# A change to a kernel

A Trainium2 kernel in raw Bass. Each change is traced through the code before it is run; then its result is given, and at the end why.

## The inputs

From the reference program:

~~~python
kernel_name = 'mk_metaformer_d1_conv_nchw768_r4_6ead0f'
~~~

The reference program's inputs, by name, type and shape:

~~~text
x: float32 [8, 192, 16, 16]
L0_conv_Wq: float32 [192, 192]
L0_conv_Wk: float32 [192, 192]
L0_conv_Wv: float32 [192, 192]
L0_conv_Wo_w: float32 [192, 192]
L0_conv_Wo_b: float32 [192]
L0_conv_rel_pos_bias: float32 [12, 225]
L0_conv_rel_coords: int32 [64, 64]
L0_ffn_Ws: float32 [192, 9]
L0_ffn_bs: float32 [9]
L0_ffn_W1: float32 [9, 192, 768]
L0_ffn_b1: float32 [9, 768]
L0_ffn_W2: float32 [9, 768, 192]
L0_ffn_b2: float32 [9, 192]
~~~

## The kernel

This version passes the check below. Parts that the changes do not touch are left out, as marked.

~~~python
from contextlib import ExitStack
import concourse.bass as bass
from concourse import mybir
F32 = mybir.dt.float32
F16 = mybir.dt.float16
I32 = mybir.dt.int32
U32 = mybir.dt.uint32
ALU = mybir.AluOpType
ACT = mybir.ActivationFunctionType
AX = mybir.AxisListType.X
B, C, IMG = 8, 192, 16
WS, NH = 8, 12
HD = C // NH
L = WS * WS
T = 128
NT = B * IMG * IMG // T
TPI = IMG * IMG // T
CH = 96
NE, FF = 9, 768
NF = FF // 128
# ... lines 21 to 25 left out
GW = HG * L
HEAD_GROUPS = (0, 2, 1)
NP = NH // 2
# ... lines 29 to 31 left out
SF = 64.0
S_SCALE = 1.0 / float(HD) ** 0.5
LC = C - 128
TAIL = 128 - LC
HW = C + LC
XW = HW + C + TAIL
ONE = HW + C
KB = LC + 2
DRAIN = 5
GROUP = 4
ROUTE_STEP = 2 * GROUP + 3
# ... lines 43 to 48 stand in the diff
X_HI, X_MIX, X_LO, X_BIAS = range(4)
PACKED = ((HI, X_HI, 128), (LO, X_HI, 128), (HI, X_LO, 128), (MIX, X_MIX, 128), (BIAS, X_BIAS, KB))
def packed_transposes(pe, bank, rows, ident16):
# ... lines 52 to 58 left out
def build(nc, x, Wq, Wk, Wv, Wo_w, Wo_b, rpb, rel, Ws, bs, W1, b1, W2, b2, out):
    xs = nc.dram_tensor("sorted_tokens", (NE * REG, XW), F16, kind="Internal").ap()
    ys = nc.dram_tensor("sorted_outputs", (NR * T, C), F32, kind="Internal").ap()
    b1_rows = nc.dram_tensor("b1_rows", (2, NE, FF), F16, kind="Internal").ap()
    bias_by_head = nc.dram_tensor("bias_by_head", (NH, L, L), F32, kind="Internal").ap()
    with ExitStack() as whole:
        def sbw(name, shape, dt):
            return whole.enter_context(nc.sbuf_tensor(name, shape, dt))
        def sem(name):
            return whole.enter_context(nc.semaphore(name))
# ... lines 69 to 71 left out
        w1s = sbw("w1s", [128, NE, 4, FF], F16)
        w1stage = sbw("w1stage", [128, 2, FF], F32)
        w2stage = sbw("w2stage", [128, NF, C], F32)
# ... lines 75 to 77 left out
        w2s = sbw("w2s", [128, NE, 2, NF, C], F16)
# ... lines 79 to 100 left out
        stage_1 = attention(nc, locals())
        stage_2 = experts(nc, locals(), stage_1)
        fused(nc, stage_1, stage_2, whole)
def fused(nc, stage_1, stage_2, whole):
    block = whole.enter_context(nc.Block())
    @block.sync
    def _(sp):
        pads, tiles = stage_2["sync"](sp)
        stage_1["sync"](sp, pads)
        tiles()
    @block.gpsimd
    def _(pool):
        stage_1["gpsimd"](pool)
        stage_2["gpsimd"](pool)
    @block.scalar
    def _(act):
        tile = stage_2["scalar"](act)
# ... lines 118 to 131 stand in the diff
        stage_1["tensor"](pe, hidden, outputs, counts)
        for n in range(DRAIN, LAST_TILE_STEP):
            tile(n)
def attention(nc, g):
    (ident, ident16, ones16, w1s, w2s,  x2, xhl, xhT, lg, tri, ltm, eio, kio, jio, xs) = (
        g[n] for n in ("ident", "ident16", "ones16", "w1s", "w2s", "x2", "xhl", "xhT",
# ... lines 138 to 140 left out
    b2s, pid, w1stage, w2stage = (g[n] for n in ("b2s", "pid", "w1stage", "w2stage"))
# ... lines 142 to 148 left out
    SB = 3
    HP = 32
    LG = L // 4
    with ExitStack() as ctx:
# ... lines 153 to 156 left out
        def sem(name):
            return g["whole"].enter_context(nc.semaphore(name))
# ... lines 159 to 162 left out
        ka = sb("ka", [128, 2, 2, HG, L], F32)
        kc = sb("kc", [RG, 2, 2, HG, L], F32)
        v2 = sb("v2", [128, VB, 2, NP, 2, VW], F32)
        sc = sb("sc", [128, SB, NH * L], F32)
        pT = sb("pT", [128, 2, NP, T], F32)
        on = sb("on", [128, C], F32)
        oT = sb("oT", [CH + 1, 2, T], F32)
        xhf = sb("xhf", [128, C], F32)
        bias = sb("bias", [128, NH * L], F32)
# ... lines 172 to 182 left out
        mx = sb("mx", [128, 2, NH], F32)
# ... lines 184 to 191 left out
        b1stage = room[0:NE, 1024:1024 + FF]
        B1_TILE = 8
        b1hl = xhT[0:NE, B1_TILE:, :, :].rearrange("p t b n -> p (t b n)")[:, 0:2 * FF].rearrange(
            "p (a f) -> p a f", a=2)
        w2flat = w2s[:, :, :, :, :].rearrange("p e a f c -> p (e a f c)")
        per_e = 2 * NF * C
        hot = w2flat[0:TH, HOT_E * per_e:HOT_E * per_e + 2 * L * L].rearrange("p (k l m) -> p k l m", k=2, l=L)
        away = sc[:, :, :].rearrange("p s c -> p (s c)").bitcast(F16)[:, 0:2 * HL * L].rearrange(
            "p (i c) -> p i c", i=2)
        bias_rows = pT[:, :, :, :].rearrange("p s n q -> p (s n q)")[:, 0:2 * 8 * L].rearrange(
# ... lines 202 to 230 left out
        ohc_ready = sem("ohc_ready")
        hot_ready = sem("hot_ready")
        bias_mm = sem("bias_mm")
        bias_kept = sem("bias_kept")
        bias_stored = sem("bias_stored")
        away_ready = sem("away_ready")
# ... lines 237 to 243 stand in the diff
        b1_parked = sem("b1_parked")
        b1_stored = sem("b1_stored")
        w1_lo = sem("w1_lo")
        w1_tail = sem("w1_tail")
        w2_hi = sem("w2_hi")
        w2_lo = sem("w2_lo")
# ... lines 250 to 261 left out
        kbd_ready = sem("kbd_ready")
        v_kept = [sem("v_kept0"), sem("v_kept1")]
        s_mm = sem("s_mm")
        s_biased = sem("s_biased")
        s_max = sem("s_max")
        s_sub = sem("s_sub")
        p_ready = sem("p_ready")
        pT_mm = [sem("pT_mm0"), sem("pT_mm1")]
        pT_kept = [sem("pT_kept0"), sem("pT_kept1")]
        pv_mm = sem("pv_mm")
        rden_ready = sem("rden_ready")
        o_norm = sem("o_norm")
# ... lines 274 to 293 left out
        scattered = sem("scattered")
        PE_PROGRAM = (("x_to_tokens", 0), ("project_values", 1), ("weights_to_keys_1", 4),
                      ("output_projection", 5), ("xh_to_channels", 7), ("project", 1), ("scores", 2),
                      ("attend", 4), ("ranks", 0), ("parked_outputs", DRAIN_STEP + 1), ("logits", 7), ("normed_to_channels", 0),
# ... lines 298 to 304 stand in the diff
        DVE_PROGRAM = (("statistics_1", 0), ("keep_values_1", 1), ("weightsT_1", 4),
                       ("residual", 5), ("xh", 6), ("normed", 0), ("head_blocks", 1), ("add_bias", 2),
                       ("normalise", 4), ("slots", 0), ("keep_logits", 7), ("row_max", 2),
# ... lines 308 to 311 left out
        QUARTERS = 4 * LATE_E
# ... lines 313 to 315 left out
        def values(h):
            return p_v[h * L:(h + 1) * L, 0:C].rearrange("p (w n d) -> p w n d", w=2, n=NP)
        def score_cols(place):
            return slice(place * GW, (place + 1) * GW)
        def stages(step, program, functions, split):
            by_name = {f.__name__: f for f in functions}
            quarter = 2 * (step - FIRST_SPLIT)
            for name, lag in program:
# ... lines 324 to 327 left out
                elif name in ROUTING:
                    group, rest = divmod(step - ROUTE_STEP + (name == "choose"), GROUP)
                    if rest == 0 and 0 <= group < NT // GROUP:
                        by_name[name](group)
                elif 0 <= step - lag < NT:
                    by_name[name](step - lag)
        def ahead(stage, t, other):
            names = [name for name, _ in PE_PROGRAM]
            lags = dict(PE_PROGRAM)
            n = t + lags[stage] - lags[other] + (names.index(other) < names.index(stage))
            return max(0, min(n, NT))
        def sync_part(sp, pads):
            def packed(stage, weights, loaded):
                sp.dma_start(stage[:, HI, :], weights[0:128]).then_inc(loaded, 16)
                for half in range(2):
                    sp.dma_start(stage[half * LC:(half + 1) * LC, MIX, :], weights[128:C]).then_inc(loaded, 16)
# ... lines 344 to 358 left out
            def copy_tail(e):
                sp.dma_start(w1s[0:LC, e, BIAS, :], w1s[0:LC, e, MIX, :]).then_inc(w1_tail, 16)
# ... lines 361 to 369 left out
            sp.dma_start(woT[CH:CH + 1, 0, :], Wo_b.unsqueeze(0)).then_inc(small_loaded, 16)
            sp.wait_ge(dve_consts, 3)
            packed(wsr, Ws, small_loaded)
            sp.dma_start(wsr[0:LC, BIAS, :], Ws[128:C]).then_inc(small_loaded, 16)
            for place in (LC, LC + 1):
                sp.dma_start(wsr[place:place + 1, BIAS, :], bs.unsqueeze(0)).then_inc(small_loaded, 16)
# ... lines 376 to 378 left out
            def weight_halves(e, k):
                c = slice(k * FF // 2, (k + 1) * FF // 2)
                r = slice(k * NF // 2, (k + 1) * NF // 2)
                if e >= 1:
                    sp.wait_ge(w1_lo, 2 * (e - 1) + k + 1)
                sp.dma_start(w1stage[:, HI, c], W1[e, 0:128, c]).then_inc(w1_loaded[k], 16)
# ... lines 385 to 387 left out
                if e >= 1:
                    sp.wait_ge(w2_lo, 2 * (e - 1) + k + 1)
                sp.dma_start(w2stage[:, r, :], W2[e].rearrange("(f p) c -> p f c", p=128)[:, r, :]
                             ).then_inc(w2_loaded[k], 16)
            for e in range(NE):
# ... lines 393 to 400 left out
                if e == 0:
# ... lines 402 to 405 left out
                    for half in range(2):
                        sp.dma_start(w1s[LC + half:LC + half + 1, :, BIAS, :], b1_rows[half:half + 1, :, :]
                                     ).then_inc(b1_stored, 16)
            pads()
            sp.wait_ge(w1_hi, 2 * NE)
            copy_tail(NE - 1)
            sp.wait_ge(w1_tail, 16 * NE)
# ... lines 413 to 415 left out
            sp.wait_ge(b1_stored, 16 * 2)
        def gpsimd_part(pool):
# ... lines 418 to 448 left out
            pool.memset(ltm[:, :, 0:1], 0.0).then_inc(consts0, 1)
            pool.wait_ge(consts0, 18)
# ... lines 451 to 456 stand in the diff
                                   ALU.subtract).then_inc(s_sub, 1)
            def inverse_deviation(t, ln, eps, ready, shifted, done):
# ... lines 459 to 462 left out
                pool.tensor_tensor(r, r, minus_half[:, :], ALU.pow).then_inc(done, 1)
# ... lines 464 to 471 left out
            def xh_low(t):
                pool.wait_ge(xh_hi, t + 1)
                pool.tensor_tensor(xhl[:, t, HW:HW + C], xhf[:, :], xhl[:, t, 0:C], ALU.subtract
                                   ).then_inc(xh_lo, 1)
            def split_low(e, k):
                if k < 2:
                    pool.wait_ge(w1_hi, 2 * e + k + 1)
                    c = slice(k * FF // 2, (k + 1) * FF // 2)
                    pool.tensor_tensor(w1s[:, e, LO, c], w1stage[:, HI, c], w1s[:, e, HI, c], ALU.subtract
                                       ).then_inc(w1_low0, 1)
                    pool.wait_ge(w1_low0, 2 * e + k + 1)
                    if issued:
                        pool.wait_ge(scattered, 16 * len(issued))
                    mix = w1s[LC:128, e, MIX, c]
                    pool.tensor_tensor(mix, w1stage[LC:128, MIX, c], mix, ALU.subtract).then_inc(w1_lo, 1)
                    pool.wait_ge(w1_lo, 2 * e + k + 1)
                else:
                    r = slice((k - 2) * NF // 2, (k - 1) * NF // 2)
# ... lines 490 to 518 stand in the diff
                pool.indirect_dma_start(out=xs, out_offset=bass.IndirectOffsetOnAxis(ap=slot[:, t:t + 1], axis=0),
                                        in_=xhl[:, t, :], in_offset=None
                                        ).then_inc(scattered, 16)
                issued.append(t)
            def zero_rows(experts):
                for e in experts:
                    pool.memset(w1s[LC:128, e, BIAS, :], 0.0).then_inc(w1_zeroed, 1)
                pool.wait_ge(w1_zeroed, experts[-1] + 1)
            for step in range(STEPS):
                if step == 2:
# ... lines 529 to 540 stand in the diff
                act.dma_start(watt[:, m, :, :],
                              mats[m].rearrange("(r o) c -> o r c", r=2)).then_inc(watt_loaded[m // 2], 16)
            def keep_weights(matrices):
# ... lines 544 to 553 left out
            def keep_table():
                act.wait_ge(dve_consts, 4)
                act.wait_ge(tab_mm, 1)
                act.activation(tab16[:, :, 0, 0:NH], p_n[0:TH, 0:2 * NH].rearrange("p (k h) -> p k h", k=2), ACT.Copy
                               ).then_inc(small_hi, 1)
            def small_weights():
                act.wait_ge(small_loaded, 16 * 10)
                act.activation(ws16[:, HI:BIAS + 1, :], wsr[:, :, :], ACT.Copy, scale=SF).then_inc(small_hi, 1)
                act.activation(b2s[:, :], b2stage[:, :], ACT.Copy, scale=SF).then_inc(small_hi, 1)
                act.activation(b1hl[:, 0, :], b1stage, ACT.Copy, scale=SF).then_inc(small_hi, 1)
# ... lines 564 to 588 left out
            def keep_values_0(t):
                act.wait_ge(v_mm, t + 1)
                if t >= VB:
                    act.wait_ge(pv_mm, t - VB + 1)
                if t == 0:
                    act.wait_ge(dve_consts, 11)
                act.activation(v2[0:L, t % VB, :, :, 0, 0:HD], values(0), ACT.Copy).then_inc(v_kept[0], 1)
            def exponentials(t):
                act.wait_ge(s_sub, t + 1)
                act.activation(sc[:, t % SB, :], sc[:, t % SB, :], ACT.Exp).then_inc(p_ready, 1)
            def weightsT_0(t):
                act.wait_ge(pT_mm[0], t + 1)
                if t >= 2:
# ... lines 602 to 608 stand in the diff
                act.activation(oT[0:CH, :, :], p_n[0:CH, 0:2 * T].rearrange("p (k n) -> p k n", k=2),
                               ACT.Copy).then_inc(oT_ready, 1)
            def xh_high(t):
# ... lines 612 to 614 left out
            def keep_xhT(t):
                act.wait_ge(xhT_mm, t + 1)
                if t == B1_TILE:
                    act.wait_ge(b1_stored, 16 * 2)
                act.activation(xhT[:, t, :, :], p_n[:, 0:2 * T].bitcast(F16).rearrange("p (b n) -> p b n", b=4),
                               ACT.Copy).then_inc(xhT_ready, 1)
            def split_high(e, k):
                if k < 2:
                    act.wait_ge(w1_loaded[k], 16 * 3 * (e + 1))
                    c = slice(k * FF // 2, (k + 1) * FF // 2)
                    act.activation(w1stage[:, :, c], w1stage[:, :, c], ACT.Copy, scale=SF).then_inc(w1_scaled, 1)
                    act.wait_ge(w1_scaled, 2 * e + k + 1)
                    act.activation(w1s[:, e, HI:MIX + 1, c], w1stage[:, :, c], ACT.Copy).then_inc(w1_hi, 1)
                else:
# ... lines 629 to 632 left out
                    r = slice((k - 2) * NF // 2, (k - 1) * NF // 2)
                    act.activation(w2stage[:, r, :], w2stage[:, r, :], ACT.Copy, scale=SF).then_inc(w2_scaled, 1)
                    act.wait_ge(w2_scaled, 2 * e + k - 1)
                    act.activation(w2s[:, e, 0, r, :], w2stage[:, r, :], ACT.Copy).then_inc(w2_hi, 1)
            def late_high(part, k):
                if part == 2:
                    act.wait_ge(w2_loaded[k], 16 * (LATE_E + 1))
                    c = slice(k * NF // 2, (k + 1) * NF // 2)
                    act.activation(w2s[:, LATE_E, 0, c, :], w2stage[:, c, :], ACT.Copy, scale=SF).then_inc(w2_hi, 1)
                else:
                    act.wait_ge(w1_loaded[k], 16 * 3 * (LATE_E + 1))
                    c = slice(k * FF // 2, (k + 1) * FF // 2)
                    act.activation(w1s[:, LATE_E, HI:MIX + 1, c], w1stage[:, :, c], ACT.Copy, scale=SF
                                   ).then_inc(w1_hi, 1)
# ... lines 647 to 658 left out
            for step in range(2, STEPS):
                if step == 2:
                    small_weights()
# ... lines 662 to 670 stand in the diff
            dve.memset(wsr[LC:128, BIAS, :], 0.0).then_inc(dve_consts, 1)
            dve.memset(b2stage[:, :], 0.0).then_inc(dve_consts, 1)
            dve.memset(tab16[:, :, :, :], 0.0).then_inc(dve_consts, 1)
# ... lines 674 to 685 left out
            def table_low():
                dve.wait_ge(small_hi, 1)
                dve.tensor_tensor(tab16[:, :, 1, 0:NH], p_n[0:TH, 0:2 * NH].rearrange("p (k h) -> p k h", k=2),
                                  tab16[:, :, 0, 0:NH], ALU.subtract).then_inc(small_lo, 1)
            def small_weights():
                dve.wait_ge(small_hi, 4)
                dve.wait_ge(consts, 1)
                for lo, src, hi in (
                        (ws16[:, LO, :], wsr[:, HI, :], ws16[:, HI, :]),
                        (ws16[LC:128, MIX, :], wsr[LC:128, MIX, :], ws16[LC:128, MIX, :]),
                        (ws16[LC:LC + 1, BIAS, :], wsr[LC:LC + 1, BIAS, :], ws16[LC:LC + 1, BIAS, :]),
                        (b2s[ER:2 * ER, :], b2stage[ER:2 * ER, :], b2s[ER:2 * ER, :]),
                        (b1hl[:, 1, :], b1stage, b1hl[:, 0, :])):
                    dve.scalar_tensor_tensor(out=lo, in0=src, scalar=SF, in1=hi, op0=ALU.mult,
                                             op1=ALU.subtract).then_inc(small_lo, 1)
# ... lines 701 to 706 left out
                dve.tensor_scalar(base16[0:1, :], eio[0:1, :], float(REG), None, ALU.mult).then_inc(route_consts, 1)
                dve.wait_ge(pid_ready, 1)
                dve.tensor_scalar(ohc[:, :], pid[:, 0:1].to_broadcast([128, T]), 0.0, None, ALU.is_equal
                                  ).then_inc(ohc_ready, 1)
# ... lines 711 to 725 left out
            def normed(t):
# ... lines 727 to 729 left out
                dve.scalar_tensor_tensor(out=xn[:, :], in0=x2[:, t, :], scalar=mv[:, 0, t % 2, 0:1],
                                         in1=rstd[:, 0, t % 2:t % 2 + 1].to_broadcast([128, C]),
                                         op0=ALU.subtract, op1=ALU.mult).then_inc(xn_ready, 1)
# ... lines 733 to 737 left out
            def head_blocks(t):
# ... lines 739 to 742 left out
                for dst, keys in ((ka, p_qk[:, 2 * T:3 * T]), (kc, p_qk[RG:2 * RG, T:2 * T])):
                    rows = 128 if dst is ka else RG
                    shape = [rows, 2, HG, L]
                    blk = dve.tensor_tensor(
                        dst[:, t % 2, :, :, :],
                        keys.rearrange("p (w m) -> p w m", w=2).unsqueeze(2).to_broadcast(shape),
                        mask[128 - rows:128, :].unsqueeze(1).unsqueeze(3).to_broadcast(shape), ALU.mult)
                blk.then_inc(kbd_ready, 1)
            def keep_values_1(t):
# ... lines 752 to 756 left out
                dve.tensor_copy(v2[L:2 * L, t % VB, :, :, 1, 0:HD], values(1)).then_inc(v_kept[1], 1)
            def add_bias(t):
# ... lines 759 to 761 left out
                if t >= SB:
                    dve.wait_ge(pT_mm[0], t - SB + 1)
                    dve.wait_ge(pT_mm[1], t - SB + 1)
                dve.scalar_tensor_tensor(out=sc[:, t % SB, :], in0=p_s[:, 0:NH * L], scalar=S_SCALE,
                                         in1=bias[:, :], op0=ALU.mult, op1=ALU.add).then_inc(s_biased, 1)
            def row_max(t):
# ... lines 768 to 775 stand in the diff
                    dve.wait_ge(pv_mm, t - 1)
                dve.tensor_copy(pT[:, t % 2, 3:6, :], p_t[1][:, 0:3 * T].rearrange("p (n q) -> p n q", n=3)
                                ).then_inc(pT_kept[1], 1)
            def normalise(t):
                dve.wait_ge(pv_mm, t + 1)
                heads = p_v[:, 0:NH * VW].rearrange("p (h d) -> p h d", h=NH)
# ... lines 782 to 787 left out
                dve.tensor_tensor(on[:, :].rearrange("p (h d) -> p h d", h=NH), heads[:, :, 0:HD],
                                  rden[:, :].unsqueeze(2).to_broadcast([128, NH, HD]), ALU.mult).then_inc(o_norm, 1)
            def residual(t):
                dve.wait_ge(wo_mm, t + 1)
                dve.scalar_tensor_tensor(out=x2[:, t, :], in0=p_x[:, 0:C], scalar=1.0, in1=x2[:, t, :],
                                         op0=ALU.mult, op1=ALU.add).then_inc(x2_ready, 1)
# ... lines 794 to 797 left out
            def xh(t):
# ... lines 799 to 802 left out
                dve.scalar_tensor_tensor(out=xhf[:, :], in0=x2[:, t, :], scalar=mv[:, 1, t % 2, 0:1],
                                         in1=rstd[:, 1, t % 2:t % 2 + 1].to_broadcast([128, C]),
                                         op0=ALU.subtract, op1=ALU.mult).then_inc(xh_ready, 1)
            def keep_logits(t):
                dve.wait_ge(lg_mm, t + 1)
                dve.tensor_scalar(lg[:, t, :], p_x[:, 0:NE], 1.0 / SF, None, ALU.mult).then_inc(lg_kept, 1)
# ... lines 809 to 813 left out
            def of_group(group):
                return slice(group * GROUP, (group + 1) * GROUP)
            def by_expert(column):
                return column.unsqueeze(2).to_broadcast([128, GROUP, NE])
            def over_tiles(row):
                return row.unsqueeze(1).to_broadcast([128, GROUP, NE])
            def choose(group):
# ... lines 821 to 824 left out
                link(dve.tensor_reduce(top, lg[:, ts, :], AX, ALU.max))
                link(dve.tensor_tensor(lg[:, ts, :], lg[:, ts, :], by_expert(top), ALU.subtract))
                link(dve.scalar_tensor_tensor(out=cand[:, ts, :], in0=lg[:, ts, :], scalar=0.0,
                                              in1=over_tiles(eio9[:, :]), op0=ALU.is_ge, op1=ALU.mult))
                link(dve.tensor_reduce(expert, cand[:, ts, :], AX, ALU.min))
                dve.tensor_tensor(oh[:, ts, :], over_tiles(eio9[:, :]), by_expert(expert), ALU.is_equal
                                  ).then_inc(oh_ready, 1)
            def slots(group):
# ... lines 833 to 835 left out
                link(dve.tensor_tensor(cand[:, ts, :],
                                       p_x[:, RANK:RANK + GROUP * NE].rearrange("p (t e) -> p t e", e=NE),
# ... lines 838 to 843 stand in the diff
            table_low()
            one_hots(0)
# ... lines 846 to 854 left out
            for step in range(2, STEPS):
                if step == 2:
                    small_weights()
                stages(step, DVE_PROGRAM, (statistics_1, normed, head_blocks, keep_values_1, add_bias, row_max,
# ... lines 859 to 864 stand in the diff
                if i == 1:
                    pe.wait_ge(away_ready, 1)
# ... lines 867 to 869 left out
                for h in range(2):
                    for l in range(16):
                        row = i * HL + 16 * h + l
                        bank = p_s[0:TH, l * L:(l + 1) * L] if h == 0 else p_t[l // 8][0:TH, (l % 8) * L:(l % 8 + 1) * L]
                        mm = pe.matmul(bank, ident16[0:L, row:row + 1].to_broadcast([L, TH]), idx16, start=True,
# ... lines 875 to 888 left out
            def transpose_table():
                pe.wait_ge(tab_loaded, 16 * 3)
                for k in range(2):
                    mm = pe.transpose(p_n[0:TH, k * NH:(k + 1) * NH], tab[:, k * TH:(k + 1) * TH],
                                      ident[0:NH, 0:NH])
# ... lines 894 to 908 left out
            def bank_read(stage, t, readers):
# ... lines 910 to 1020 left out
            def ranks(group):
# ... lines 1022 to 1029 left out
                for t in range(group * GROUP):
                    pe.matmul(bank, ones16[:, :], oh[:, t, :].unsqueeze(1).to_broadcast([128, GROUP, NE]),
                              start=False, stop=False, skip_group_check=True)
                pe.matmul(bank, ones16[:, :], base16[:, :].unsqueeze(1).to_broadcast([128, GROUP, NE]),
                          start=False, stop=True, skip_group_check=True).then_inc(rank_mm, 1)
            def parked_outputs(n):
                if n == DRAIN - 1:
                    counts()
                if n < DRAIN:
# ... lines 1039 to 1065 left out
            for step in range(2, STEPS):
                stages(step, PE_PROGRAM, (x_to_tokens, normed_to_channels, project, project_values, scores,
                                          weights_to_keys_0, weights_to_keys_1, attend, keep_busy, attended_to_channels,
                                          output_projection, xh_to_channels, logits, ranks, parked_outputs), None)
                if 0 <= step - DRAIN_STEP < DRAIN:
# ... lines 1071 to 1077 stand in the diff
    (ident, ident16, ones16, w1s, w2s,  x2, xhl, xhT, lg, tri, ltm, eio, kio, jio, pmax, omp, slot, etile, xs,
     ys, out) = (
        g[n] for n in ("ident", "ident16", "ones16", "w1s", "w2s", "x2", "xhl", "xhT",
# ... lines 1081 to 1084 left out
    b2s, pid, w1stage, w2stage, row = (g[n] for n in ("b2s", "pid", "w1stage", "w2stage", "row"))
    HF = NF // 2
    YB, GB, FB = 4, NT, 4
    FIRST = DRAIN + 6
# ... lines 1089 to 1098 left out
    def mixes(step):
        first = 3 * (step - MIX_STEP)
        if step < MIX_STEP or step > N:
            return range(0)
        return range(min(first, NT), NT if step == N else min(first + 3, NT))
    with ExitStack() as ctx:
        def sb(name, shape, dt):
            return ctx.enter_context(nc.sbuf_tensor(name, shape, dt))
        def sem(name):
            return g["whole"].enter_context(nc.semaphore(name))
        hf = sb("hf", [128, 2, 2, HF * T], F32)
        hp = sb("hp", [128, 2, 2, NF, T], F16)
        y0 = sb("y0", [128, DRAIN, C], F32)
# ... lines 1112 to 1115 left out
        w1d = sb("w1d", [128, 2, 4, FF], F16)
        w2d = sb("w2d", [128, 2, 2, NF, C], F16)
# ... lines 1118 to 1121 left out
        fin = w2stage[:, 0:FB, :]
# ... lines 1123 to 1162 left out
        def sync_part(sp):
# ... lines 1164 to 1175 left out
            def tiles():
                sp.wait_ge(rtile_ready, 1)
                sp.wait_ge(padded, 16 * NE)
                sp.wait_ge(front["scattered"], 16 * NT)
# ... lines 1180 to 1193 left out
        def scalar_part(act):
            def hidden(n):
                for h in range(2):
# ... lines 1197 to 1200 left out
                    act.activation(hp[:, n % 2, 0, HF * h:HF * h + HF, :],
                                   p_h[n % 2][h][:, 0:HF * T].rearrange("p (f t) -> p f t", f=HF), ACT.Gelu,
                                   scale=1.0 / SF).then_inc(h_hi[h], 1)
# ... lines 1204 to 1222 left out
        def vector_part(dve):
# ... lines 1224 to 1233 left out
            def probabilities():
# ... lines 1235 to 1237 left out
                link(dve.scalar_tensor_tensor(out=pmax[:, :], in0=expert, scalar=float(-NE), in1=total, op0=ALU.is_gt,
                                              op1=ALU.mult))
                link(dve.tensor_scalar(omp[:, :], pmax[:, :], -1.0 / SF, 1.0 / SF, ALU.mult, ALU.add))
            count, tiles, first, end = (cnt[:, i, :] for i in range(4))
            spare = cnt[:, 4, 0:1]
            def tile_counts():
                dve.wait_ge(count_mm, 1)
                link(dve.tensor_copy(count, p_k[:, 0:NE]))
                dve.scalar_tensor_tensor(out=rpad[:, :], in0=eio[0:1, :], scalar=float(REG), in1=count[0:1, :],
                                         op0=ALU.mult, op1=ALU.add).then_inc(rpad_ready, 1)
                above = big[:, 0:NE * NT].rearrange("p (e k) -> p e k", e=NE)
                link(dve.tensor_tensor(above, count.unsqueeze(2).to_broadcast([128, NE, NT]),
                                       kio[:, :].unsqueeze(1).to_broadcast([128, NE, NT]), ALU.is_gt))
                link(dve.tensor_reduce(tiles, above, AX, ALU.add))
                before = big[:, 0:NE * NE].rearrange("p (e k) -> p e k", e=NE)
                link(dve.tensor_tensor(before, tiles.unsqueeze(1).to_broadcast([128, NE, NE]), ltm[:, :, :], ALU.mult))
                link(dve.tensor_reduce(first, before, AX, ALU.add))
                link(dve.tensor_tensor(end, first, tiles, ALU.add))
                link(dve.tensor_scalar(spare, tiles[:, NE - 1:NE], float(T), float((NE - 1) * REG), ALU.mult, ALU.add))
            def tile_experts():
                chosen = [128, NR, NE - 1]
                passed = big[:, 0:NR * (NE - 1)].rearrange("p (j e) -> p j e", e=NE - 1)
                link(dve.tensor_tensor(passed, end[:, 1:NE].unsqueeze(1).to_broadcast(chosen),
                                       jio[:, :].unsqueeze(2).to_broadcast(chosen), ALU.is_le))
                link(dve.tensor_reduce(ejf[:, 0, :], passed, AX, ALU.add))
# ... lines 1263 to 1265 left out
                link(dve.tensor_tensor(passed, passed, tiles[:, 1:NE].unsqueeze(1).to_broadcast(chosen), ALU.mult))
                link(dve.tensor_reduce(ejf[:, 2, :], passed, AX, ALU.add))
                link(dve.tensor_tensor(ejf[:, 2, :], jio[:, :], ejf[:, 2, :], ALU.subtract))
                link(dve.tensor_scalar(ejf[:, 3, :], ejf[:, 1, :], float(REG), None, ALU.mult))
                link(dve.scalar_tensor_tensor(out=ejf[:, 4, :], in0=ejf[:, 2, :], scalar=float(T), in1=ejf[:, 3, :],
                                              op0=ALU.mult, op1=ALU.add))
                dve.tensor_scalar(rtile[:, :], ejf[0:1, 4, :], spare[0:1, :], None, ALU.min
                                  ).then_inc(rtile_ready, 1)
            def gather_rows():
                link(dve.scalar_tensor_tensor(out=count, in0=eio[:, :], scalar=-float(REG) / T, in1=first, op0=ALU.mult,
                                              op1=ALU.add))
                link(dve.tensor_tensor(cand[:, :, :], oh[:, :, :], count.unsqueeze(1).to_broadcast([128, NT, NE]),
                                       ALU.mult))
                link(dve.tensor_reduce(total, cand[:, :, :], AX, ALU.add))
                dve.scalar_tensor_tensor(out=row[:, :], in0=total, scalar=float(T), in1=slotf, op0=ALU.mult,
                                         op1=ALU.add).then_inc(rows_ready, 1)
            def weights_1(j):
                if j == 0:
# ... lines 1284 to 1289 stand in the diff
                e = dve.value_load(etile[0:1, j:j + 1], min_val=0, max_val=NE - 1)
                if j >= 2:
                    dve.wait_ge(h_mm[1], routed_at(j - 2) + 1)
                dve.tensor_copy(w1d[:, j % 2, :, :], w1s[:, e, :, :]).then_inc(w1_copied, 1)
                return e
            def weights_2(j, e):
                if j >= 2:
                    dve.wait_ge(y_mm, routed_at(j - 2) + 1)
                dve.tensor_copy(w2d[:, j % 2, :, :, :], w2s[:, e, :, :, :]).then_inc(w2_copied, 1)
            def hidden_lo(n):
                for h in range(2):
# ... lines 1301 to 1303 left out
                    dve.tensor_tensor(hp[:, n % 2, 1, HF * h:HF * h + HF, :],
                                      hf[:, n % 2, h, :].rearrange("p (f t) -> p f t", f=HF),
                                      hp[:, n % 2, 0, HF * h:HF * h + HF, :], ALU.subtract).then_inc(h_lo[h], 1)
            def keep_y(n):
                kind, i = TILES[n]
                dve.wait_ge(y_mm, n + 1)
                if n < DRAIN:
                    dve.tensor_copy(y0[:, n, :], p_y[n % 2][:, 0:C]).then_inc(y_kept, 1)
                elif kind == "common":
                    dve.scalar_tensor_tensor(out=x2[:, i, :], in0=p_y[n % 2][:, 0:C], scalar=omp[:, i:i + 1],
                                             in1=x2[:, i, :], op0=ALU.mult, op1=ALU.add).then_inc(y_kept, 1)
                else:
                    if i >= YB:
                        dve.wait_ge(y_stored[i % YB], 16 * (i // YB))
                    dve.tensor_scalar(yo[:, i % YB, :], p_y[n % 2][:, 0:C], 1.0 / SF, None, ALU.mult
                                      ).then_inc(y_kept, 1)
            def add_early(t):
                if t == 0:
                    dve.wait_ge(y_kept, DRAIN)
                dve.scalar_tensor_tensor(out=x2[:, t, :], in0=y0[:, t, :], scalar=omp[:, t:t + 1],
                                         in1=x2[:, t, :], op0=ALU.mult, op1=ALU.add).then_inc(y0_added, 1)
            def mix(t):
                dve.wait_ge(gathered[t % GB], 16 * (t // GB + 1))
                if t < DRAIN:
# ... lines 1328 to 1331 left out
                dve.scalar_tensor_tensor(out=fin[:, t % FB, :], in0=sel[:, t % GB, :], scalar=pmax[:, t:t + 1],
                                         in1=x2[:, t, :], op0=ALU.mult, op1=ALU.add).then_inc(mixed, 1)
# ... lines 1334 to 1359 left out
        def tensor_part(pe):
            def hidden(n):
# ... lines 1362 to 1365 left out
                elif n == 1:
                    for h in range(2):
                        pe.wait_ge(front["pT_kept"][h], NT)
                else:
                    pe.wait_ge(front["s_biased"], NT)
                    pe.wait_ge(front["b1_stored"], 16 * 2)
                    pe.wait_ge(front["w1_tail"], 16)
                    for half_done in ("w1_hi", "w1_lo", "w2_hi", "w2_lo"):
                        pe.wait_ge(front[half_done], 2)
                if kind == "common":
                    pe.wait_ge(front["xhT_ready"], i + 1)
# ... lines 1377 to 1388 left out
            def outputs(n):
# ... lines 1390 to 1392 left out
                elif n == 1:
                    pe.wait_ge(front["o_norm"], NT)
                else:
                    pe.wait_ge(front["q_kept"], NT)
                    pe.wait_ge(front["kbd_ready"], NT)
                    pe.wait_ge(front["ohc_ready"], 1)
# ... lines 1399 to 1414 left out
            def counts():
                pe.wait_ge(front["oh_ready"], NT // GROUP)
# ... lines 1417 to 1444 left out
def kernel(**inputs):
# ... lines 1446 to 1451 left out
    for name in _INS:
        a = _np.ascontiguousarray(inputs[name])
        arrays[f"in_{name}_dram"] = a
        args.append(nc.dram_tensor(f"in_{name}_dram", a.shape, _mybir.dt.from_np(a.dtype), kind="ExternalInput").ap())
    for i, (shape, dtype) in enumerate(_OUTS):
        dt = _mybir.dt.from_np(_np.dtype(dtype))
        args.append(nc.dram_tensor(f"out_{i}_dram", shape, dt, kind="ExternalOutput").ap())
# ... lines 1459 to 1462 left out
~~~

## The check

Each version is built for the chip and then run in the instruction-level simulator with its race detector on. The run must end, and the outputs must be finite and agree with the reference within bounds. A version can fail by a data race, a semaphore race, a deadlock, NaN or inf, wrong values, a read of memory that it has not written, or a refusal by the build. The simulator fills memory that was never written with NaN and refuses most reads of bytes that still belong to an earlier tile.

## Change 1, to the kernel above

~~~diff
--- before.py
+++ after.py
@@ -43,6 +43,7 @@
 REG = (NT + 2) * T
 RANK = 2 * T
 DRAIN_STEP = NT + 2
+LATE = {DRAIN + 1: (2, 1), DRAIN + 2: (1, 0), DRAIN + 3: (1, 1)}
 LAST_TILE_STEP = NT + NR + 2
 ER = 32
 HI, MIX, BIAS, LO = range(4)
@@ -118,14 +119,18 @@
         late_high = stage_1["scalar"](act, tile)
         for n in range(DRAIN, LAST_TILE_STEP):
             tile(n)
-            if n < DRAIN + 2:
-                late_high(1, n - DRAIN)
+            if n in LATE:
+                late_high(*LATE[n])
     @block.vector
     def _(dve):
         tile = stage_2["vector"](dve)
-        stage_1["vector"](dve, tile)
+        late_low = stage_1["vector"](dve, tile)
         for n in range(DRAIN, LAST_TILE_STEP):
             tile(n)
+            if n == DRAIN + 1:
+                late_low(2, 0)
+            if n - 1 in LATE:
+                late_low(*LATE[n - 1])
     @block.tensor
     def _(pe):
         hidden, outputs, counts, tile = stage_2["tensor"](pe)
@@ -237,7 +242,6 @@
         bias_ready = sem("bias_ready")
         w1_scaled = sem("w1_scaled")
         w2_scaled = sem("w2_scaled")
-        late_scaled = sem("late_scaled")
         w1_hi = sem("w1_hi")
         w1_low0 = sem("w1_low0")
         w1_zeroed = sem("w1_zeroed")
@@ -298,7 +302,6 @@
                       ("weights_to_keys_0", 3), ("keep_busy", 1), ("attended_to_channels", 4))
         ROUTING = ("choose", "ranks", "slots")
         LATE_E = NE - 1
-        LATE_STEP = DRAIN_STEP + 1
         ACT_PROGRAM = (("keep_x", 0), ("keep_attendedT", 5), ("keep_values_0", 1), ("split", 0),
                        ("keep_queries", 1), ("keep_xhT", 7), ("exponentials", 3), ("xh_high", 6), ("split", 0),
                        ("keep_normedT", 0), ("weightsT_0", 3))
@@ -451,6 +454,8 @@
             pool.memset(ones16[:, :], 1.0).then_inc(consts, 1)
             issued = []
             def softmax_shift(t):
+                if t == NT - 1:
+                    return
                 pool.wait_ge(s_max, t + 1)
                 s = sc[:, t % SB, :].rearrange("p (h m) -> p h m", h=NH)
                 pool.tensor_tensor(s, s, mx[:, t % 2, :].unsqueeze(2).to_broadcast([128, NH, L]),
@@ -490,29 +495,6 @@
                     pool.wait_ge(w2_hi, 2 * e + k - 1)
                     pool.tensor_tensor(w2s[:, e, 1, r, :], w2stage[:, r, :], w2s[:, e, 0, r, :], ALU.subtract
                                        ).then_inc(w2_lo, 1)
-            def late_low(part, k):
-                if part == 2:
-                    stage, done, low = w2stage, w2_hi, w2_lo
-                    c = slice(k * NF // 2, (k + 1) * NF // 2)
-                else:
-                    stage, done, low = w1stage, w1_hi, w1_lo
-                    c = slice(k * FF // 2, (k + 1) * FF // 2)
-                pool.wait_ge(done, 2 * LATE_E + k + 1)
-                pool.tensor_scalar(stage[:, :, c] if part == 1 else stage[:, c, :],
-                                   stage[:, :, c] if part == 1 else stage[:, c, :], SF, None, ALU.mult
-                                   ).then_inc(late_scaled, 1)
-                pool.wait_ge(late_scaled, 2 * (2 - part) + k + 1)
-                if part == 2:
-                    pool.tensor_tensor(w2s[:, LATE_E, 1, c, :], w2stage[:, c, :], w2s[:, LATE_E, 0, c, :], ALU.subtract
-                                       ).then_inc(w2_lo, 1)
-                else:
-                    pool.tensor_tensor(w1s[:, LATE_E, LO, c], w1stage[:, HI, c], w1s[:, LATE_E, HI, c], ALU.subtract
-                                       ).then_inc(w1_low0, 1)
-                    pool.wait_ge(w1_low0, 2 * LATE_E + k + 1)
-                    pool.wait_ge(scattered, 16 * len(issued))
-                    mix = w1s[LC:128, LATE_E, MIX, c]
-                    pool.tensor_tensor(mix, w1stage[LC:128, MIX, c], mix, ALU.subtract).then_inc(w1_lo, 1)
-                    pool.wait_ge(w1_lo, 2 * LATE_E + k + 1)
             def scatter(t):
                 pool.wait_ge(slots_ready, t // GROUP + 1)
                 pool.wait_ge(xh_lo, t + 1)
@@ -529,12 +511,8 @@
                     pool.wait_ge(rstd1, 2)
                     zero_rows(range(NE))
                 stages(step, POOL_PROGRAM, (rstd_1, softmax_shift, rstd_2, xh_low, scatter), split_low)
-                if LATE_STEP <= step < LATE_STEP + 2:
-                    late_low(2, step - LATE_STEP)
             for t in range(STEPS - 3 * GROUP, NT):
                 scatter(t)
-            for k in range(2):
-                late_low(1, k)
         def scalar_part(act, tile):
             act.dma_start(idx, rel).then_inc(idx_loaded, 16)
             for m in range(2, 4):
@@ -602,7 +580,11 @@
                     act.wait_ge(pv_mm, t - 1)
                 act.activation(pT[:, t % 2, 0:3, :], p_t[0][:, 0:3 * T].rearrange("p (n q) -> p n q", n=3), ACT.Copy
                                ).then_inc(pT_kept[0], 1)
+            attended = []
             def keep_attendedT(t):
+                if t in attended:
+                    return
+                attended.append(t)
                 act.wait_ge(oT_mm, t + 1)
                 if t >= 1:
                     act.wait_ge(wo_mm, t)
@@ -662,9 +644,10 @@
                 stages(step, ACT_PROGRAM, (keep_x, keep_normedT, keep_queries, keep_values_0, exponentials, weightsT_0,
                                            keep_attendedT, xh_high, keep_xhT), split_high)
                 if 0 <= step - DRAIN_STEP < DRAIN:
+                    if step - 4 < NT:
+                        keep_attendedT(step - 4)
                     tile(step - DRAIN_STEP)
-                if LATE_STEP <= step < LATE_STEP + 2:
-                    late_high(2, step - LATE_STEP)
+            late_high(2, 0)
             return late_high
         def vector_part(dve, tile):
             dve.memset(tab[:, :], 0.0).then_inc(dve_consts, 1)
@@ -768,8 +751,12 @@
                 dve.wait_ge(s_biased, t + 1)
                 if t >= 2:
                     dve.wait_ge(s_sub, t - 1)
-                dve.tensor_reduce(mx[:, t % 2, :], sc[:, t % SB, :].rearrange("p (h m) -> p h m", h=NH), AX, ALU.max
-                                  ).then_inc(s_max, 1)
+                s = sc[:, t % SB, :].rearrange("p (h m) -> p h m", h=NH)
+                dve.tensor_reduce(mx[:, t % 2, :], s, AX, ALU.max).then_inc(s_max, 1)
+                if t == NT - 1:
+                    dve.wait_ge(s_max, NT)
+                    dve.tensor_tensor(s, s, mx[:, t % 2, :].unsqueeze(2).to_broadcast([128, NH, L]),
+                                      ALU.subtract).then_inc(s_sub, 1)
             def weightsT_1(t):
                 dve.wait_ge(pT_mm[1], t + 1)
                 if t >= 2:
@@ -838,6 +825,22 @@
                                        oh[:, ts, :], ALU.mult))
                 link(dve.tensor_reduce(r16[:, 3, ts], cand[:, ts, :], AX, ALU.add))
                 dve.tensor_copy(slot[:, ts], r16[:, 3, ts]).then_inc(slots_ready, 1)
+            def late_low(part, k):
+                if part == 2:
+                    c = slice(k * NF // 2, (k + 1) * NF // 2)
+                    dve.wait_ge(w2_hi, 2 * LATE_E + k + 1)
+                    dve.scalar_tensor_tensor(out=w2s[:, LATE_E, 1, c, :], in0=w2stage[:, c, :], scalar=SF,
+                                             in1=w2s[:, LATE_E, 0, c, :], op0=ALU.mult, op1=ALU.subtract
+                                             ).then_inc(w2_lo, 1)
+                else:
+                    c = slice(k * FF // 2, (k + 1) * FF // 2)
+                    dve.wait_ge(w1_hi, 2 * LATE_E + k + 1)
+                    dve.scalar_tensor_tensor(out=w1s[:, LATE_E, LO, c], in0=w1stage[:, HI, c], scalar=SF,
+                                             in1=w1s[:, LATE_E, HI, c], op0=ALU.mult, op1=ALU.subtract
+                                             ).then_inc(w1_low0, 1)
+                    mix = w1s[LC:128, LATE_E, MIX, c]
+                    dve.scalar_tensor_tensor(out=mix, in0=w1stage[LC:128, MIX, c], scalar=SF, in1=mix, op0=ALU.mult,
+                                             op1=ALU.subtract).then_inc(w1_lo, 1)
             round_indices()
             away_from_row(0)
             statistics_1(0)
@@ -859,6 +862,7 @@
                                            weightsT_1, normalise, residual, xh, keep_logits, choose, slots), None)
                 if 0 <= step - DRAIN_STEP < DRAIN:
                     tile(step - DRAIN_STEP)
+            return late_low
         def tensor_part(pe, hidden, outputs, counts):
             pe.wait_ge(consts, 1)
             def broadcast_indices(i):
@@ -1071,7 +1075,7 @@
                     hidden(step - DRAIN_STEP)
         return dict(sync=sync_part, gpsimd=gpsimd_part, scalar=scalar_part, vector=vector_part, tensor=tensor_part,
                     p_x=p_x, p_n=p_n, p_qk=p_qk, p_v=p_v, p_s=p_s, p_t=p_t, xhT_ready=xhT_ready, lg_kept=lg_kept,
-                    w1_tail=w1_tail, w1_hi=w1_hi, w1_lo=w1_lo, w2_hi=w2_hi, w2_lo=w2_lo, b1_stored=b1_stored, ohc_ready=ohc_ready,
+                    w1_low0=w1_low0, w1_tail=w1_tail, w1_hi=w1_hi, w1_lo=w1_lo, w2_hi=w2_hi, w2_lo=w2_lo, b1_stored=b1_stored, ohc_ready=ohc_ready,
                     s_biased=s_biased, pT_kept=pT_kept, o_norm=o_norm, q_kept=q_kept, kbd_ready=kbd_ready,
                     oh_ready=oh_ready, slots_ready=slots_ready, scattered=scattered)
 def experts(nc, g, front):
@@ -1284,6 +1288,7 @@
                     dve.wait_ge(front["b1_stored"], 16 * 2)
                     dve.wait_ge(front["w1_tail"], 16 * NE)
                     dve.wait_ge(front["w1_hi"], 2 * NE)
+                    dve.wait_ge(front["w1_low0"], 2 * NE)
                     dve.wait_ge(front["w1_lo"], 2 * NE)
                     dve.wait_ge(front["w2_hi"], 2 * NE)
                     dve.wait_ge(front["w2_lo"], 2 * NE)
~~~

### Trace

1. The diff, in order.
- `LATE` maps tiles 6, 7, 8 to `(2,1)`, `(1,0)`, `(1,1)`.
- `fused`: ACT runs `late_high(*LATE[n])` after `tile(n)`. DVE runs `late_low` (2,0) after tile 6, (2,1) after 7, (1,0) after 8, (1,1) after 9.
- `late_scaled` and `LATE_STEP` are removed.
- Pool: `softmax_shift(15)` returns at once. Its `late_low` and the four calls are removed.
- ACT: `keep_attendedT` may run once per t, early from step 18. `late_high(2, 0)` follows the step loop.
- DVE: `row_max(15)` also subtracts and increments `s_sub`. A new `late_low` writes expert 8's low parts in `w1s` and `w2s`.
- `w1_low0` is exported, and `weights_1(0)` waits for 18 of it.

2. Constants. NT = 8·256/128 = 16, LC = 64, LATE_E = 8, DRAIN_STEP = 18, FIRST = 11. `LATE` stands after `DRAIN = 5`, so its name is bound.

3. Are the values of the late parts kept? ACT's `late_high` writes `w2s[:, 8, 0, c, :]` from the unscaled stage with `scale=SF`. The old Pool code scaled the stage in place and subtracted. The new DVE form computes `w2stage * SF - hi` in one instruction. SF is 64, a power of two, so the product is exact. `w1s[:, 8, LO, c]` uses `w1stage[:, HI, c]` likewise, and `mix` uses rows 64 to 127 of both inputs. The stage stays unscaled because `late_high` does not write it. Values agree.

4. Operand legality. Both inputs of each new DVE instruction start at the same partition, 0 or 64, so no two SBUF inputs lie in different quadrants. Outputs are in SBUF, so narrow fp16 is allowed. The scalar is an immediate. The in-place `mix` has identical element positions for input and output, and fp32 against fp16 inputs already appear in `small_weights`.

5. Semaphore counts for expert 8. ACT increments `w2_hi` to 17 after the loop and to 18 after tile 6. It increments `w1_hi` to 17 after tile 7 and 18 after tile 8. DVE waits `w2_hi` 17 after its tile 6, 18 after 7, `w1_hi` 17 after 8, 18 after 9. Each wait's increment is one tile earlier on ACT, so ACT never needs DVE's later work for it. `w1_low0`, `w1_lo` and `w2_lo` each get 16 from Pool and 2 from DVE, 18 in all, which `weights_1(0)` waits for.

6. Can DVE wait for its own later increments? `weights_1(0)` waits `w1_lo` 18, and the last comes after tile 9. With FIRST = 11 the copy may be issued at tile 10, but the calls lie in lines 1334 to 1359, left out. No printed line puts it at 9 or earlier.

7. Sync: `sp.wait_ge(w1_hi, 2 * NE)` now passes only after ACT's tile 8, then `copy_tail(8)` and `tiles()`. A deadlock would need ACT's tiles 5 to 8 to depend on a routed gather. With FIRST = 11 these appear to be common tiles reading `xhT`, though TILES itself is left out. `w1_tail` 144 then arrives before `weights_1(0)` needs it.

8. Can a DVE increment stand in for a Pool one? Sync waits `w2_lo` 16 before loading half 1 of expert 8. DVE's first late increment needs `w2_hi` 17, which needs only half 0 loaded, thus `w2_lo` 15. If Pool's quarter (7,3) were outstanding, DVE's increment would satisfy 16. DVE at tile 6 has finished `xh(15)`, which hangs on Pool's `rstd_2(15)`. The split covers 32 quarters at two a step, 16 steps from FIRST_SPLIT. If that start is early, Pool's splits precede `rstd_2(15)`. FIRST_SPLIT and lines 799 to 802 are left out. For `w1_lo`, late increments wait for `w1_hi` 17, with the same Pool work long before.

9. Removed waits. Pool's `scattered` wait before `mix` goes with its block. The scatters read `xhl` and `slot`, not `w1s`, so the DVE write of `mix` does not touch their bytes. `tiles()` still waits `scattered` 256. `copy_tail(8)` uses partitions 0 to 63 while `mix` writes 64 to 127, so they are disjoint.

10. Is `w2stage` reused too soon? `fin` is `w2stage[:, 0:FB, :]`, written by `mix(t)` on DVE. The last DVE reads come after tile 7, and ACT's reads are covered by `w2_hi` 18. `mix` needs gathers that come after sync passes `w1_hi` 18, which ACT gives after tile 8. That does not by itself order it after DVE's tile 7, but `mix` is issued on DVE itself at MIX_STEP, and gathers need routed outputs, which need `weights_1(0)`. So the reuse comes later.

11. `keep_attendedT`. At step 18 `stages` runs t = 13, then the added call runs t = 14, and at step 19 `stages` finds 14 in the list. Step 19 adds 15; step 20 has t = 16 and is refused by `step - 4 < NT`. The waits are `oT_mm` 15 and `wo_mm` 14. PE runs `attended_to_channels(14)` at step 18 (lag 4) and `output_projection(13)` at step 18 (lag 5), both before its `hidden(0)`. ACT's step 18 stages are already issued, so neither waits on the ACT tile. The overwrite of single-buffered `oT` is guarded by `wo_mm`. No cycle.

12. `row_max(15)` on DVE. Slot 15 % 3 = 0, `mx` slot 1. Waits: `s_biased` 16, `s_sub` 14, then `s_max` 16 before the subtraction reads `mx`. That orders the same-engine read. Total `s_sub` is 15 from Pool plus 1, so ACT's last `wait_ge(s_sub, 16)` is met.

13. Does DVE's increment possibly overtake Pool's `softmax_shift(14)`? ACT's `exponentials(14)` waits 15. If Pool's fifteenth were outstanding at 14, DVE's would give 15. DVE's direct wait is only 14. Other edges at step 17: `keep_logits(10)` follows Pool's `xh_low(10)`, and `xh(11)` follows `rstd_2(11)`. Whether either comes after `softmax_shift(14)` depends on the order and lags of POOL_PROGRAM, in lines left out. A rstd_2 placed behind the shift in step 16 would close it. The printed lines neither prove nor exclude it.

14. Weighing. Arithmetic, totals, operands and `oT` reuse hold. The riskiest new access is `exponentials(14)` reading `sc` under a `s_sub` count with two producers, a possible semaphore race. The line that would close it is a DVE wait on Pool's `rstd_2(11)` if Pool issues that after the shift. Next is the hidden place of `weights_1(0)`, a possible deadlock. No printed line yields a certain fault, so a pass is forecast with moderate confidence.

Verdict before the run: it passes the check (chance of passing: 62 in 100).

### Result

The version failed with a semaphore race.

~~~text
SemaphoreRace: DVE (I-2937) increments semaphore 160:s_sub from 15 to 16 and is not ordered after Activation (I-1764)'s wait for it >= 15, which can be met by Pool (I-1107) (incremented it to 15) and also by this update: on hardware the wait may pass after either.
~~~

## Trying a fix

Step 13 found it: DVE's `row_max(15)` raises `s_sub` from 15 to 16 unordered after Activation's wait for 15 or Pool's fifteenth increment. DVE must wait for 15 before subtracting. Step 8's mixed producers of `w2_lo`, `w1_lo` and `w1_low0` likewise need explicit waits in `late_low`.

~~~diff
--- before.py
+++ after.py
@@ -756,4 +756,5 @@
                 if t == NT - 1:
                     dve.wait_ge(s_max, NT)
+                    dve.wait_ge(s_sub, NT - 1)
                     dve.tensor_tensor(s, s, mx[:, t % 2, :].unsqueeze(2).to_broadcast([128, NH, L]),
                                       ALU.subtract).then_inc(s_sub, 1)
@@ -830,4 +831,5 @@
                     c = slice(k * NF // 2, (k + 1) * NF // 2)
                     dve.wait_ge(w2_hi, 2 * LATE_E + k + 1)
+                    dve.wait_ge(w2_lo, 2 * LATE_E + k)
                     dve.scalar_tensor_tensor(out=w2s[:, LATE_E, 1, c, :], in0=w2stage[:, c, :], scalar=SF,
                                              in1=w2s[:, LATE_E, 0, c, :], op0=ALU.mult, op1=ALU.subtract
@@ -836,4 +838,6 @@
                     c = slice(k * FF // 2, (k + 1) * FF // 2)
                     dve.wait_ge(w1_hi, 2 * LATE_E + k + 1)
+                    dve.wait_ge(w1_low0, 2 * LATE_E + k)
+                    dve.wait_ge(w1_lo, 2 * LATE_E + k)
                     dve.scalar_tensor_tensor(out=w1s[:, LATE_E, LO, c], in0=w1stage[:, HI, c], scalar=SF,
                                              in1=w1s[:, LATE_E, HI, c], op0=ALU.mult, op1=ALU.subtract
~~~

DVE's sixteenth `s_sub` increment now follows Pool's fifteenth, which Activation's wait counted. Pool's shift 14 needs only `s_max` 15, already issued by DVE, so a cycle is unlikely. The late waits need 16 from Pool and then 17 from DVE itself, and totals stay 18. The remaining risk is a second fault hidden by the first, such as the left-out place of `weights_1(0)` or an unseen reader of the moved parts. Chance of passing: 80 in 100.

The patched version passed the check.

The run confirms that a DVE wait for 15 on `s_sub` cures the race; the patched version was not run on a chip. It adds an order: DVE's subtraction now waits for Pool's `softmax_shift(14)`. The `late_low` waits were not tested alone. For `w2_lo`, "likewise need" is unproven and rests on left-out lines. For `w1_lo` and `w1_low0` it is wrong: DVE first waits for `w2_hi` 18, and sync starts the load behind that count only after its wait for `w1_lo` 16, which follows Pool's sixteenth increments of both. Step 8 does not name `w1_low0`. "Needs only `s_max` 15" also passes over Pool's queue order, partly left out.

## Why change 1 failed

For a wait for at least a count, an increment that the wait did not count is safe when it is ordered after the wait, or after the increments that the wait counted. It races when it is ordered after neither and the wait can also be met by it. The refusal and the passing run together bear this out. The patch adds no edge from ACT's wait, only one from Pool's last increment.

In the earlier kernel Pool alone incremented `s_sub`, so its queue order put each increment after the ones before it.

A chip would be harmed if DVE's increment landed before Pool's last one: ACT would then exponentiate scores still being shifted. If Pool's were always first, a count of 15 would still imply that Pool's shift was done. The refusal shows that the failing version held no such order. Neither case was run on a chip.

The trace in hindsight. Step 13 reached the exact place and asked a sufficient question: whether DVE's increment could overtake Pool's. Its remedy, an edge that puts DVE after Pool's shift, is the kind that the patched version supplies. What it left open was whether POOL_PROGRAM already gave such an edge, and the refusal answers that it did not.

Step 12 counted 15 plus 1 and checked that the last wait is met, not the wait for 15 beneath it. Step 14 then forecast a pass while an open race was listed. Step 5 says that each increment comes one tile earlier on ACT; `w2_hi` 17 comes before ACT's tile 5 while DVE waits for it after tile 6, which does no harm. DVE's own `s_sub` wait of 14 was the printed warning, since it stops one short of Pool's last increment.

The possible deadlock of step 14 did not occur: the patched version keeps the late calls and passes.

To carry over. When the last increment of a counted semaphore moves to another engine, take each wait that does not count it, first the one for one count less. Look for an edge to the new increment, either from that wait or from the old producer's increments that the wait counted. If neither is there, one wait on the new producer for the old producer's full count supplies it.
